# A change to a kernel

A Trainium2 kernel in raw Bass. Each change is traced through the code before it is run; then its result is given, and at the end why.

## The inputs

The reference program's inputs, by name, type and shape:

~~~text
x: float32 [2, 2048, 512]
ctx_1024: float32 [2, 77, 512]
L0_attn_W_in: float32 [1552, 512]
L0_attn_conv_w: float32 [1536, 4]
L0_attn_conv_b: float32 [1536]
L0_attn_A_param: float32 [16]
L0_attn_dt_bias: float32 [16]
L0_attn_W_out: float32 [512, 512]
L0_xattn_q_w: float32 [512, 512]
L0_xattn_q_b: float32 [512]
L0_xattn_k_w: float32 [512, 512]
L0_xattn_k_b: float32 [512]
L0_xattn_v_w: float32 [512, 512]
L0_xattn_v_b: float32 [512]
L0_xattn_o_w: float32 [512, 512]
L0_xattn_o_b: float32 [512]
L0_ffn_slot_query: float32 [1, 16, 512]
L0_ffn_d_Wq: float32 [512, 512]
L0_ffn_d_Wk: float32 [512, 512]
L0_ffn_d_Wv: float32 [512, 512]
L0_ffn_d_Wo: float32 [512, 512]
L0_ffn_d_bq: float32 [512]
L0_ffn_d_bk: float32 [512]
L0_ffn_d_bv: float32 [512]
L0_ffn_d_bo: float32 [512]
L0_ffn_c_Wq: float32 [512, 512]
L0_ffn_c_Wk: float32 [512, 512]
L0_ffn_c_Wv: float32 [512, 512]
L0_ffn_c_Wo: float32 [512, 512]
L0_ffn_c_bq: float32 [512]
L0_ffn_c_bk: float32 [512]
L0_ffn_c_bv: float32 [512]
L0_ffn_c_bo: float32 [512]
L0_ffn_e_ln_g: float32 [16, 512]
L0_ffn_e_ln_b: float32 [16, 512]
L0_ffn_e_W1: float32 [16, 512, 2048]
L0_ffn_e_b1: float32 [16, 2048]
L0_ffn_e_Wg: float32 [16, 512, 2048]
L0_ffn_e_bg: float32 [16, 2048]
L0_ffn_e_W2: float32 [16, 2048, 512]
L0_ffn_e_b2: float32 [16, 512]
~~~

## The kernel

This version passes the check below. Parts that the changes do not touch are left out, as marked.

~~~python
from contextlib import ExitStack
import concourse.bass as bass
import concourse.mybir as mybir
F32 = mybir.dt.float32
ALU = mybir.AluOpType
ACT = mybir.ActivationFunctionType
AX = mybir.AxisListType
P = 128
BATCH, SEQ, D = 2, 2048, 512
TOKENS = BATCH * SEQ
TILES = TOKENS // P
CHUNKS = SEQ // P
# ... lines 13 to 27 left out
EPS = 1e-5
SCALE = float(HD) ** -0.5
# ... lines 30 to 98 left out
def wait_later(eng, sem, value):
    if not isinstance(value, int) or value > 0:
        eng.wait_ge(sem, value)
MIXER_SEMS = ("zeros", "halo_zeros", "proj_done", "proj_out", "halo_done", "tap_done", "conv_step", "convCB", "prod_done", "convX_step", "convX",
              "b_turned", "btok_done", "x_turned", "xs_done", "scores_done", "scores_masked", "state_done",
              "state_added", "y_done", "yT_done", "out_done", "res_done", "ln_step", "stats_done", "x1_done")
# ... lines 105 to 131 left out
        last = nc.scalar.activation(conv[:, m0 + i, :], bank[:, i * BT:(i + 1) * BT], ACT.Identity, bias=convb[:, m0 + i:m0 + i + 1], scale=taps[:, m0 + i, HALO:TAPS])
# ... lines 133 to 156 left out
        last = nc.gpsimd.tensor_tensor(conv, conv, product[:, k, :, :], ALU.add)
# ... lines 158 to 411 left out
                nc.scalar.activation(hold["decay"][:], neg[:, 0, :, :].rearrange("p h c -> p c h"), ACT.Copy).then_inc(s["tables_ready"], 1)
                for q in range(3, NP):
                    take(q)
                act.wait_ge(s["rates_turned"], 1)
                nc.scalar.activation(rateT[:].rearrange("p i t -> p (i t)"), RATES[:], ACT.Copy).then_inc(s["rates_out"], 1)
                for k in range(KC):
                    act.wait_ge(s["m1_ready"], k + 1)
                    nc.scalar.activation(hold["m1"][:, k, :], M1[k][:, 0:SROWS], ACT.Copy).then_inc(s["m1_done"], 1)
            def running_sums(dve, sums, carry, out, first, before):
                def flat(x):
                    return x[:].rearrange("p b h c -> p (b h c)")
                n = BATCH * HEADS * CHUNKS
                dve.wait_ge(s["carry_steps"], first)
                nc.vector.tensor_tensor_scan(flat(carry)[:, 1:n], flat(within)[:, 0:n - 1], before[:, 0:n - 1], 0.0, ALU.mult, ALU.add).then_inc(s["carry_steps"], 1)
                dve.wait_ge(s["carry_steps"], first + 1)
                nc.vector.memset(carry[:, :, :, 0], 0.0).then_inc(s["carry_steps"], 1)
                dve.wait_ge(s["carry_steps"], first + 2)
                return nc.vector.tensor_tensor(flat(out), sums, flat(carry), ALU.add)
            @block.vector
            def _(dve):
                nc.vector.memset(within[:], 1.0).then_inc(s["carry_steps"], 1)
                dve.wait_ge(s["carry_steps"], 1)
                nc.vector.memset(within[:, :, :, 0], 0.0).then_inc(s["carry_steps"], 1)
                dve.wait_ge(s["small"], SMALL_AP)
                dve.wait_ge(s["kb_in"], 16)
                dve.wait_ge(s["k_ready"], 1)
                for i in range(GROUPS // 2):
                    gs = slice(2 * i, 2 * i + 2)
                    last = nc.vector.tensor_tensor(hold["k"][:, :, gs, :].rearrange("p b g s -> p g b s"),
                                                   bank[2 + i][:].rearrange("p (g r) -> p g r", g=2)[:, :, 0:BATCH * CTX].rearrange("p g (b s) -> p g b s", b=BATCH),
                                                   broadcast(kb[:, gs].unsqueeze(2).unsqueeze(3), [P, 2, BATCH, CTX]), ALU.add)
                last.then_inc(s["kbd_done"], 1)
                dve.wait_ge(s["vb_in"], 16)
                for b in range(BATCH):
                    dve.wait_ge(s["v_ready"], b + 1)
                    nc.vector.tensor_tensor(vtok[:, b, :], bank[4 + b][0:CTX, :], vb[:], ALU.add).then_inc(s["vtok_ready"], 1)
                for b in range(BATCH):
                    dve.wait_ge(s["softplus"], 2 * b + 1)
                    nc.vector.tensor_scalar(zrelu[:, b, :], bank[b][:], bias[:], 0.0, ALU.add, ALU.max).then_inc(s["dt_steps"], 1)
                    dve.wait_ge(s["dt_steps"], 2 * b + 1)
                    nc.vector.tensor_scalar(zrelu[:, b, :], zrelu[:, b, :], apar[:], None, ALU.mult).then_inc(s["dt_steps"], 1)
                dve.wait_ge(s["dt_steps"], 2 * BATCH)
                for i, b in enumerate((1, 0)):
                    dve.wait_ge(s["logs"], i + 1)
                    nc.vector.scalar_tensor_tensor(arow[:, b, :], zln[:, b, :], apar[:], zrelu[:, b, :], ALU.mult, ALU.add).then_inc(s["a_ready"], 1)
                for i, b in enumerate((1, 0)):
                    dve.wait_ge(s["a_turned"], i + 1)
                    nc.vector.tensor_copy(atok[:, b, :, :].rearrange("p h (q i) -> p i q h", q=QB),
                                          bank[2 + b][:].rearrange("p (i q h) -> p i q h", i=4, q=QB)[:, :, :, 0:HEADS]).then_inc(s["atok_ready"], 1)
                dve.wait_ge(s["sums1"], 1)
                running_sums(dve, bank[0][:], carry, cum, 2, bank[1][:]).then_inc(s["cum_ready"], 1)
                convolve(nc, dve, hold, NX)
                dve.wait_ge(s["sums2"], 1)
                running_sums(dve, bank[0][:], carry, cume, 4, bank[1][:]).then_inc(s["norm_steps"], 1)
                def by_head(x):
                    return x.rearrange("p (g h) c -> p c g h", g=GROUPS)
                dve.wait_ge(s["exp_ready"], 2)
                dve.wait_ge(s["norm_steps"], 1)
                nc.vector.tensor_tensor(norm[:], pos[:, 1, :, :], cume[:, 1, :, :], ALU.mult).then_inc(s["norm_steps"], 1)
                nc.vector.reciprocal(rate[:, 0, :, :].rearrange("p c (h g) -> p c g h", g=GROUPS), by_head(cume[:, 0, :, :])).then_inc(s["tables_done"], 1)
                dve.wait_ge(s["norm_steps"], 2)
                nc.vector.reciprocal(rnorm[:], norm[:]).then_inc(s["norm_steps"], 1)
                dve.wait_ge(s["norm_steps"], 3)
                nc.vector.tensor_tensor(rate[:, 1, :, :].rearrange("p c (h g) -> p c g h", g=GROUPS), by_head(pos[:, 0, :, :]),
                                        by_head(rnorm[:]), ALU.mult).then_inc(s["tables_done"], 1)
                dve.wait_ge(s["q_ready"], 1)
                for h in range(HG):
                    r = slice(h * HD, (h + 1) * HD)
                    last = nc.vector.tensor_tensor(sqbd[r, :, h, :], bank[2][r, 0:GROUPS * SLOTS].rearrange("p (g q) -> p g q", g=GROUPS),
                                                   broadcast(qb[r, :].unsqueeze(2), [HD, GROUPS, SLOTS]), ALU.add)
                last.then_inc(s["sq_ready"], 1)
                for q in range(NX + 1, NP):
                    convolve(nc, dve, hold, q)
                dve.wait_ge(s["kbias_ready"], 1)
                nc.vector.tensor_scalar(hold["kbias"][:], KBIAS[:, 0:SM], SCALE, None, ALU.mult).then_inc(s["tables_done"], 1)
LN_STEPS = 14
MAGIC = 0x5F3759DF
def norm_stats(nc, sem, x, stats):
# ... lines 490 to 497 stand in the diff
    for i in range(n):
        last = nc.vector.bn_aggr(stats[:, i, 6:8], stats[:, i, 0:6])
    last.then_inc(sem, 1)
    dve.wait_ge(sem, first + 2)
    nc.vector.tensor_tensor(var, var, stats[:, 0:n, 7:8], ALU.add).then_inc(sem, 1)
    dve.wait_ge(sem, first + 3)
# ... lines 504 to 518 stand in the diff
    return column_factors(nc, dve, sem, first, stats[:, 0, 0:6], stats)
def column_factors(nc, dve, sem, first, parts, stats):
    var, y, t, half = stats[:, 0, 8:9], stats[:, 0, 9:10], stats[:, 0, 10:11], stats[:, 0, 12:13]
    INT = mybir.dt.int32
    dve.wait_ge(sem, first + 1)
    nc.vector.memset(var, EPS)
    nc.vector.bn_aggr(stats[:, 0, 6:8], parts).then_inc(sem, 1)
    dve.wait_ge(sem, first + 2)
    nc.vector.tensor_scalar(var, var, stats[:, 0, 7:8], None, ALU.add)
    nc.vector.tensor_scalar(half, stats[:, 0, 7:8], EPS, -0.5, ALU.add, ALU.mult).then_inc(sem, 1)
    dve.wait_ge(sem, first + 3)
    nc.vector.tensor_scalar(y.bitcast(INT), var.bitcast(INT), 1, None, ALU.logical_shift_right).then_inc(sem, 1)
    dve.wait_ge(sem, first + 4)
    nc.vector.tensor_scalar(y.bitcast(INT), y.bitcast(INT), -1.0, float(MAGIC), ALU.mult, ALU.add).then_inc(sem, 1)
    for i in range(3):
        dve.wait_ge(sem, first + 5 + 2 * i)
        nc.vector.tensor_scalar(t, y, y, half, ALU.mult, ALU.mult).then_inc(sem, 1)
        dve.wait_ge(sem, first + 6 + 2 * i)
        nc.vector.tensor_scalar(y, t, 1.5, y, ALU.add, ALU.mult).then_inc(sem, 1)
    dve.wait_ge(sem, first + COLUMN_STEPS)
    return nc.vector.tensor_scalar(stats[:, 0, 11:12], stats[:, 0, 6:7], y, -1.0, ALU.mult, ALU.mult)
def layernorm(nc, dve, sem, first, x, stats, out):
    norm_stats(nc, sem, x, stats)
    norm_factors(nc, dve, sem, first, len(x), stats)
    for i in range(len(x)):
        last = nc.vector.tensor_scalar(out[i], x[i], stats[:, i, 6:7], stats[:, i, 9:10], ALU.subtract, ALU.mult)
    return last
def mixer_parts(nc, io, hold, st):
    wout = hold["wout"]
    btok = st.sb("btok", [P, D])
    xs = st.sb("xs", [P, D])
    scores = st.sb("scores", [P, HG, GROUPS, P])
    state = st.sb("state", [P, GROUPS, P])
    rateT = [st.sb(f"rateT{i}", [P, BATCH * GROUPS, P]) for i in range(2)]
    yT = st.sb("yT", [P, BATCH, D])
    xr = [st.sb(f"xr{i}", [P, BATCH, D]) for i in range(2)]
    stats = [st.sb(f"stats{i}", [P, BATCH, 12]) for i in range(2)]
    x_in = [hold["z"][:, i, :, :] for i in range(2)]
    x1 = [st.sb("x1", [P, BATCH, D]), hold["x1_spare"]]
    bank, SC = hold["banks"], hold["score_banks"]
    PROJ, BTURN, XTURN, SCORE = bank[0:2], bank[2], bank[3], [SC[:, i, :] for i in range(4)]
    STATE, Y, OUT, LAST_OUT = BTURN, XTURN, SCORE[0:2], (bank[0][:], bank[3][:])
    s = hold["mix"]
    x_arrived, x1_stored, rate_in, xT_in = st.pair("x_arrived"), st.pair("x1_stored"), st.pair("rate_in"), hold["xT_in"]
    x_v = io["x"].rearrange("(b n) d -> n b d", b=BATCH)
    x1_v = io["x1"].rearrange("(b n) d -> n b d", b=BATCH)
    rate_v = io["rates"].rearrange("(c h n) t -> c h n t", c=CHUNKS, h=HG)
    LAST = CHUNKS - 1
    LAST_PAIR = BLOCKS * NP - 1
    def load_turned(sp, b):
        sp.wait_ge(s["proj_done"], NP * (b - 1))
        sp.dma_start(hold["xT"][b % 2][:], io["xT"][:, b * BT:(b + 1) * BT].rearrange("(k p) n -> p k n", p=P)).then_inc(xT_in[b % 2], 16)
    def load_rates(sp, c):
        wait_later(sp, s["yT_done"], 2 * (c - 1))
        for h in range(HG):
            sp.dma_start(rateT[c % 2][h * HD:(h + 1) * HD, :, :], broadcast(rate_v[c, h].unsqueeze(0), [HD, BATCH * GROUPS, P])).then_inc(rate_in[c % 2], 16)
    def load_residual(sp, c):
        wait_later(sp, s["res_done"], 2 * (c - 1))
        sp.dma_start(x_in[c % 2], x_v[c * P:(c + 1) * P, :, :]).then_inc(x_arrived[c % 2], 16)
    def store(sp, c):
        sp.wait_ge(s["x1_done"], c + 1)
        sp.dma_start(x1_v[c * P:(c + 1) * P, :, :], x1[c % 2][:]).then_inc(x1_stored[c % 2], 16)
    def outputs(c):
        return OUT if c < LAST else LAST_OUT
    def project(pe, q):
        if q <= LAST_PAIR:
            project_pair(nc, pe, hold, q, PROJ[q % 2])
    def turn(pe, c):
        b, at = c // 2, (c % 2) * P
        conv = hold["conv"][b % 2]
        pe.wait_ge(s["convCB"], NCB * (b + 1))
        wait_later(pe, s["state_added"], c)
        if c < LAST:
            for g in range(GROUPS):
                last = nc.tensor.transpose(BTURN[:, g * P:(g + 1) * P], conv[:, 4 + g, at:at + P], hold["ident"][:])
            last.then_inc(s["b_turned"], 1)
        pe.wait_ge(s["convX"], NX * (b + 1))
        wait_later(pe, s["yT_done"], 2 * c)
        for g in range(GROUPS):
            last = nc.tensor.transpose(XTURN[:, g * P:(g + 1) * P], conv[:, 8 + g, at:at + P], hold["ident"][:])
        last.then_inc(s["x_turned"], 1)
    def score(pe, c):
        at, conv = (c % 2) * P, hold["conv"][c // 2 % 2]
        wait_later(pe, s["res_done"], 2 * c)
# ... lines 603 to 626 left out
    def project_out(pe, c):
        for b in range(BATCH):
# ... lines 629 to 631 left out
            last.then_inc(s["out_done"], 1)
# ... lines 633 to 641 left out
    def normalise(act, c):
        u = c % 2
        act.wait_ge(s["stats_done"], c + 1)
# ... lines 645 to 665 left out
    def rate_outputs(dve, c):
        dve.wait_ge(s["y_done"], c + 1)
        dve.wait_ge(rate_in[c % 2], 16 * HG * (c // 2 + 1))
        wait_later(dve, s["out_done"], 2 * c)
        for b in range(BATCH):
            nc.vector.tensor_tensor(yT[:, b, :], Y[:], rateT[c % 2][:, b * GROUPS:(b + 1) * GROUPS, :].rearrange("p g t -> p (g t)"), ALU.mult).then_inc(s["yT_done"], 1)
    def residual(dve, c):
# ... lines 673 to 675 left out
        for b in range(BATCH):
            dve.wait_ge(s["out_done"], 2 * c + b + 1)
            nc.vector.tensor_tensor(xr[u][:, b, :], outputs(c)[b], x_in[u][:, b, :], ALU.add).then_inc(s["res_done"], 1)
    def norm(dve, c):
        u = c % 2
        dve.wait_ge(s["res_done"], 2 * c + 2)
        wait_later(dve, s["x1_done"], c - 1)
        norm_stats(nc, s["ln_step"], [xr[u][:, b, :] for b in range(BATCH)], stats[u])
        norm_factors(nc, dve, s["ln_step"], LN_STEPS * c, BATCH, stats[u])
        nc.vector.scalar_tensor_tensor(stats[u][:, :, 11:12], stats[u][:, :, 6:7], -1.0, stats[u][:, :, 9:10], ALU.mult, ALU.mult).then_inc(s["stats_done"], 1)
# ... lines 686 to 716 left out
        first = mixer_parts(nc, io, hold, mt)
# ... lines 718 to 721 left out
def cross_rows(nc, io, hold, ring, ring_in, st, first, slots, combine):
# ... lines 723 to 746 left out
    stats, last_stats = both[:, :, 6:19], both[:, 0, 0:12]
# ... lines 748 to 752 left out
    s = st.sems("ob_in", "zeros", "mix_turned", "x1T_done", "q_done", "qT_done", "sc_done", "masked", "top_done", "shifted", "exp_done",
                "den_done", "rden_done", "normed", "pr_turned", "prT_done", "av_done", "yT_done", "o_done", "x1b_done",
                "res_done", "ln_step", "stats_done", "x2_done", "x2_turned", "x2T_done", "slot_sc", "slot_step", "slot_shift", "slot_alpha", "slot_exp", "slot_sum",
                "slot_turned", "sp_prT_done", "z_done", "z_added")
    x1_in, x2_stored, x2T_stored = st.pair("x1_in"), st.pair("x2_stored"), st.pair("x2T_stored")
    LAST = TILES - 1
# ... lines 759 to 811 left out
    def project_out(pe, t):
        pe.wait_ge(s["yT_done"], t + 1)
        if isinstance(t, int) and t == 0:
            pe.wait_ge(mix["res_done"], BATCH * CHUNKS)
# ... lines 816 to 820 left out
        if at_end(t):
            for j, bank in enumerate((TO, AV)):
                for k in range(KC):
                    last = nc.tensor.matmul(bank[:, 0:2 * P], yT[:, k, :], wo[:, k, 2 * j * P:2 * (j + 1) * P], start=(k == 0), stop=(k == KC - 1))
                last.then_inc(s["o_done"], 1)
# ... lines 826 to 828 left out
        last.then_inc(s["o_done"], 1)
# ... lines 830 to 868 left out
    def weigh_tokens(pe, t, u):
        pe.wait_ge(s["sp_prT_done"], t + 1)
        for m, to in enumerate((TOK, TO)):
            if m == 0:
                pe.wait_ge(s["x1T_done"], min(t + 4, TILES) if isinstance(t, int) else t + 4)
            else:
                pe.wait_ge(s["res_done"], min(t + 2, TILES) if isinstance(t, int) else t + 2)
# ... lines 876 to 909 left out
    def scale_rows(act, t, u, half):
        act.wait_ge(s["stats_done"], t + 1)
# ... lines 912 to 916 left out
    def scale_last_half(dve):
        dve.wait_ge(s["stats_done"], TILES)
# ... lines 919 to 930 left out
    def take_yT(act, t):
        act.wait_ge(s["av_done"], t + 1)
        wait_later(act, s["o_done"], t)
# ... lines 934 to 955 left out
        first = 3 * t
# ... lines 957 to 987 left out
    def residual(dve, t, u):
        dve.wait_ge(s["o_done"], t + 1)
        dve.wait_ge(s["x1b_done"], t + 1)
        wait_later(dve, s["x2_done"], t)
        nc.vector.tensor_tensor(xr[:], TO[:], x1b[u][:], ALU.add).then_inc(s["res_done"], 1)
    def norm(dve, t):
        dve.wait_ge(s["res_done"], t + 1)
        norm_column(nc, dve, s["ln_step"], COLUMN_STEPS * t, xr[:], stats).then_inc(s["stats_done"], 1)
    def norm_last(dve, u):
        first = COLUMN_STEPS * LAST
        dve.wait_ge(s["x1b_done"], TILES)
        dve.wait_ge(s["x2_done"], LAST)
        dve.wait_ge(s["ln_step"], first)
        for j, (bank, done) in enumerate(((TO, s["ln_step"]), (AV, s["res_done"]))):
            cols = slice(2 * j * P, 2 * (j + 1) * P)
            dve.wait_ge(s["o_done"], TILES + j)
            nc.vector.tensor_tensor(xr[:, cols], bank[:, 0:2 * P], x1b[u][:, cols], ALU.add).then_inc(done, 1)
            dve.wait_ge(done, first + 1 if j == 0 else TILES)
            nc.vector.bn_stats(last_stats[:, 6 * j:6 * j + 6], xr[:, cols]).then_inc(s["ln_step"], 1)
        column_factors(nc, dve, s["ln_step"], first + 2, last_stats[:], stats).then_inc(s["stats_done"], 1)
    def add_bias(pool, t, u, half):
        pool.wait_ge(x1_in[u], 16 * (half + 1))
        wait_later(pool, s["res_done"], t - 1)
# ... lines 1011 to 1014 left out
    def tiles(eng, body):
# ... lines 1016 to 1018 left out
        def loop(first, end, b):
            with eng.Fori(first // 2, end // 2) as i:
# ... lines 1021 to 1033 left out
    with nc.Block() as block:
        @block.sync
        def _(sp):
# ... lines 1037 to 1076 left out
            sp.wait_ge(s["res_done"], TILES)
# ... lines 1078 to 1283 left out
        def _(pool):
# ... lines 1285 to 1291 left out
            def step(t, u, half, seq):
# ... lines 1293 to 1295 left out
                if isinstance(t, int) and t == 0:
                    pool.wait_ge(mix["res_done"], BATCH * CHUNKS)
# ... lines 1298 to 1300 left out
            pool.wait_ge(s["o_done"], TILES + 1)
# ... lines 1302 to 1308 left out
def expert_parts(nc, io, hold, ring, ring_in, st):
# ... lines 1310 to 1340 left out
    stats = d.sb([P, 16])
# ... lines 1342 to 1357 left out
    s = st.sems("dbv_in", "rows_in", "small_w_in", "kv_w_in", "cwq_in", "cwo_in", "zeros", "consts", "rsum_done", "zn_done", "shares_done",
                "znT_done", "znT_last", "slots_pe", "aoT_act", "rows_dve", "o_step", "ln_step", "hm_done", "up_done", "silu_done", "gu_done",
# ... lines 1360 to 1391 left out
    def wait_done(eng, e):
        if not isinstance(e, int) or e > 0:
            eng.wait_ge(unit_used[slot_of(UNITS - 1, e - 1)], uses(UNITS - 1, e - 1) + 1)
    def expert(pe, e, u, half):
        first = isinstance(e, int) and e == 0
# ... lines 1397 to 1458 left out
    def experts(eng, body):
        for e in range(EXTRA_AT[-1] // UNITS + 1):
            body(e, e % 2, e // 2)
        with eng.Fori(EXTRA_AT[-1] // UNITS // 2 + 1, EXPERTS // 2 - 1) as i:
# ... lines 1463 to 1582 left out
    def multiply(pe):
# ... lines 1584 to 1591 left out
        for i in range(2):
            keep_busy(pe, 4)
            pe.wait_ge(s["ln_step"], (2, 4)[i])
# ... lines 1595 to 1688 left out
    def normalise(dve):
        INT = mybir.dt.int32
        mean, var, off, spread, half, y, t, middle = (stats[:, i:i + 1] for i in (6, 7, 8, 9, 10, 11, 12, 13))
# ... lines 1692 to 1702 left out
        nc.vector.tensor_tensor(o[:], WO[:, 0:P], slot, ALU.add).then_inc(s["ln_step"], 1)
        dve.wait_ge(s["ln_step"], 1)
        nc.vector.bn_stats(stats[:, 0:6], o[:]).then_inc(s["o_step"], 1)
        dve.wait_ge(s["o_step"], 2)
        nc.vector.bn_aggr(stats[:, 6:8], stats[:, 0:6]).then_inc(s["ln_step"], 1)
        dve.wait_ge(s["slots_pe"], AVERAGED + 1)
        nc.vector.tensor_tensor(off, mean, bank[7][:, 0:1], ALU.subtract).then_inc(s["ln_step"], 1)
        nc.vector.tensor_copy(middle, bank[7][:, 0:1]).then_inc(s["o_step"], 1)
        dve.wait_ge(s["ln_step"], 3)
        nc.vector.scalar_tensor_tensor(spread, off, off, var, ALU.mult, ALU.add).then_inc(s["ln_step"], 1)
        dve.wait_ge(s["o_step"], 3)
        nc.vector.scalar_tensor_tensor(centred, o[:], middle, ln_g, ALU.subtract, ALU.mult).then_inc(s["o_step"], 1)
        dve.wait_ge(s["slots_pe"], AVERAGED + 2)
        nc.vector.tensor_scalar(half, bank[7][:, 1:2], EPS, -0.5, ALU.add, ALU.mult)
        nc.vector.tensor_scalar(t, bank[7][:, 1:2], EPS, None, ALU.add).then_inc(s["ln_step"], 1)
        dve.wait_ge(s["ln_step"], 5)
        nc.vector.tensor_scalar(y.bitcast(INT), t.bitcast(INT), 1, None, ALU.logical_shift_right).then_inc(s["ln_step"], 1)
        dve.wait_ge(s["ln_step"], 6)
        nc.vector.tensor_scalar(y.bitcast(INT), y.bitcast(INT), -1.0, float(MAGIC), ALU.mult, ALU.add).then_inc(s["ln_step"], 1)
        for i in range(3):
            dve.wait_ge(s["ln_step"], 7 + 2 * i)
            nc.vector.tensor_scalar(t, y, y, half, ALU.mult, ALU.mult).then_inc(s["ln_step"], 1)
            dve.wait_ge(s["ln_step"], 8 + 2 * i)
            nc.vector.tensor_scalar(y, t, 1.5, y, ALU.add, ALU.mult).then_inc(s["ln_step"], 1)
        dve.wait_ge(s["ln_step"], 13)
        dve.wait_ge(s["o_step"], 4)
        nc.vector.scalar_tensor_tensor(h, centred, y, ln_b, ALU.mult, ALU.add).then_inc(s["rows_dve"], 1)
        nc.vector.tensor_tensor(o[:], o[:], b2, ALU.add)
        dve.wait_ge(s["slots_pe"], H_TURNED)
        turned = bank[6][:, 0:KC * ROWS]
        nc.vector.tensor_tensor(hm[0][:], turned.rearrange("p (k r) -> p k r", k=KC), broadcast(pick[:, 0:1, :], [P, KC, ROWS]), ALU.mult).then_inc(s["hm_done"], 1)
        nc.vector.tensor_copy(hT[:].rearrange("p k r -> p (k r)"), turned).then_inc(s["rows_dve"], 1)
        dve.wait_ge(s["rows_dve"], HT_DONE)
        def step(e, u, half):
            if not (isinstance(e, int) and e == EXPERTS - 1):
                masked(dve, e + 1, 1 - u)
            combine_up(dve, e)
        experts(dve, step)
        wait_done(dve, EXPERTS)
        nc.vector.tensor_copy(y4, bank[3][:]).then_inc(s["tail_dve"], 1)
        dve.wait_ge(s["tail_pe"], O_TURNED)
        dve.wait_ge(s["hm_done"], EXPERTS)
        nc.vector.tensor_copy(oT[:].rearrange("p k r -> p (k r)"), bank[5][:, 0:KC * ROWS]).then_inc(s["tail_dve"], 1)
        dve.wait_ge(s["tail_pe"], V4_DONE)
        nc.vector.tensor_copy(v4[:], bank[7][:]).then_inc(s["tail_dve"], 1)
        dve.wait_ge(s["small_w_in"], 4 * 16)
        dve.wait_ge(s["zeros"], 8)
        for src, dst, bias_, ready in ((bank[4], kbd, cbk, K_DONE), (bank[5], vbd, cbv, V_DONE)):
            dve.wait_ge(s["tail_pe"], ready)
            for hh in range(HG):
                r = slice(hh * HD, (hh + 1) * HD)
                last = nc.vector.tensor_tensor(dst[r, :, :, hh, :], src[r, 0:GROUPS * ROWS].rearrange("p (g b q) -> p g b q", g=GROUPS, b=BATCH),
                                               broadcast(bias_[r, :].unsqueeze(2).unsqueeze(3), [HD, GROUPS, BATCH, SLOTS]), ALU.add)
            last.then_inc(s["tail_dve"], 1)
    def take_values(dve, b):
        for i in range(b * SM, (b + 1) * SM):
            dve.wait_ge(s["tail_pe"], VO_DONE + i + 1)
            nc.vector.scalar_tensor_tensor(hold["vo"][:, b, i % SM, :], cbo[:], 1.0 / HEADS, bank[VO_BANKS[i]][:],
                                           ALU.mult, ALU.add).then_inc(s["vo_out"], 1)
    return dict(fetch_half_unit=fetch_half_unit, wait_ring=wait_ring, fetch_extra=fetch_extra, fetch_rows=fetch_rows, fetch_biases=fetch_biases, stream=stream, spread_bias=spread_bias, constants=constants,
                clear=clear, turn_tokens=turn_tokens, output_bias=output_bias, multiply=multiply, value_outputs=value_outputs,
                take_tokens=take_tokens, activate=activate_all, invert_sums=invert_sums, divide_tokens=divide_tokens, divide_earlier=divide_earlier,
                add_last=add_last, take_last_tokens=take_last_tokens, normalise=normalise, take_values=take_values, keep_busy=keep_busy,
                tail_act=s["tail_act"], tail_dve=s["tail_dve"], vo_out=s["vo_out"], counts=(M2_OUT, KB_OUT, VBD_DONE))
T2 = 2
def fetch_turned(sp, io, hold, i, u):
    sp.dma_start(hold["x2T"][u][:].rearrange("p t k n -> p t (k n)"),
                 io["x2T"].rearrange("(t p) n -> p t n", p=P)[:, bass.ds(i * T2, T2), :]).then_inc(hold["x2T_in"][u], 16)
def fetch_tokens(sp, io, hold, i, u):
    sp.dma_start(hold["x2"][u][:], io["x2"].rearrange("(t p) n -> p t n", p=P)[:, bass.ds(i * T2, T2), :]).then_inc(hold["x2_in"][u], 16)
def combine_parts(nc, io, hold, st):
    room = Place(hold["space"], A_AT, C_AT - D)
    STEPS = TILES // T2
    PER_SEQ = STEPS // BATCH
    x2T, x2, x2T_in, x2_in = hold["x2T"], hold["x2"], hold["x2T_in"], hold["x2_in"]
    sc = [room.sb([P, T2, SROWS]) for i in range(2)]
    pr = [room.sb([P, T2, SROWS]) for i in range(2)]
    top = [room.sb([P, T2 * HEADS]) for i in range(2)]
    den = room.sb([P, T2 * HEADS])
    rden = [room.sb([P, T2 * HEADS]) for i in range(2)]
    prT = [room.sb([P, T2, SM, P]) for i in range(2)]
    xr = [room.sb([P, T2, D]) for i in range(2)]
    stats = [room.sb([P, T2, 12]) for i in range(2)]
    out = [room.sb([P, T2, D]) for i in range(2)]
# ... lines 1787 to 1793 stand in the diff
    out_v = io["out"].rearrange("(t p) n -> p t n", p=P)
    x2_v = io["x2"].rearrange("(t p) n -> p t n", p=P)
    def load_turned(sp, i, u):
        wait_later(sp, s["sc_done"], i - 1)
        fetch_turned(sp, io, hold, i, u)
    def load_tokens(sp, i, u):
        wait_later(sp, s["res_done"], i - 1)
        fetch_tokens(sp, io, hold, i, u)
    def store(sp, i, u):
        sp.wait_ge(s["out_done"], i + 1)
        sp.dma_start(out_v[:, bass.ds(i * T2, T2), :], out[u][:]).then_inc(stored[u], 16)
    def score(pe, i, u, half, b):
        pe.wait_ge(x2T_in[u], 16 * (half + 1))
        wait_later(pe, s["sc_out"], i - 1)
        for j in range(T2):
            for k in range(KC):
                last = nc.tensor.matmul(SCORES[u][:, j * SROWS:(j + 1) * SROWS], x2T[u][:, j, k, :], hold["m2"][:, b, k, :],
                                        start=(k == 0), stop=(k == KC - 1))
        last.then_inc(s["sc_done"], 1)
    def turn(pe, i, u):
        pe.wait_ge(s["normed"], i + 1)
        wait_later(pe, s["prT_done"], i - 1)
        for j in range(T2):
            for m in range(SM):
                at = (j * SM + m) * P
                last = nc.tensor.transpose(TURNED[u][:, at:at + P], pr[u][:, j, m * P:(m + 1) * P], hold["ident"][:])
        last.then_inc(s["pr_turned"], 1)
    def at_end(i):
        return isinstance(i, int) and i >= LAST - 1
    def add_tokens(pe, i, u):
        pe.wait_ge(s["last_tokens"], 2 * 16)
        pe.wait_ge(s["res_done"], i - 1)
        for j in range(T2):
            nc.tensor.matmul(OUT[u][j][:], hold["ident"][:], last_x2[u][:, j, :], start=True, stop=False)
    def sums(i, u, j):
        return OUT[u][j][:] if at_end(i) else xr[u][:, j, :]
    def project_out(pe, i, u, b):
        if at_end(i):
            add_tokens(pe, i, u)
        pe.wait_ge(s["prT_done"], i + 1)
        wait_later(pe, s["res_done"], i - 1)
        for j in range(T2):
            for m in range(SM):
                last = nc.tensor.matmul(OUT[u][j][:], prT[u][:, j, m, :], hold["vo"][:, b, m, :], start=(m == 0 and not at_end(i)), stop=(m == SM - 1))
            last.then_inc(s["o_done"], 1)
    def take_scores(dve, i, u, b):
        dve.wait_ge(s["sc_done"], i + 1)
        wait_later(dve, s["shifted"], i - 1)
        nc.vector.scalar_tensor_tensor(sc[u][:], SCORES[u][:].rearrange("p (t r) -> p t r", t=T2), SCALE,
                                       broadcast(hold["kb2"][:, b, :, :].rearrange("p g r -> p (g r)").unsqueeze(1), [P, T2, SROWS]),
                                       ALU.mult, ALU.add).then_inc(s["sc_out"], 1)
        dve.wait_ge(s["sc_out"], i + 1)
        nc.vector.tensor_reduce(top[u][:], sc[u][:].rearrange("p t (h q) -> p (t h) q", q=SLOTS), AX.X, ALU.max).then_inc(s["top_done"], 1)
    def denominators(dve, i, u):
        dve.wait_ge(s["exp_done"], i + 1)
        nc.vector.tensor_reduce(den[:], pr[u][:].rearrange("p t (h q) -> p (t h) q", q=SLOTS), AX.X, ALU.add).then_inc(s["den_done"], 1)
        dve.wait_ge(s["den_done"], i + 1)
        wait_later(dve, s["normed"], i - 1)
        nc.vector.reciprocal(rden[u][:], den[:]).then_inc(s["rden_done"], 1)
    def residual(dve, i, u, half):
        wait_later(dve, s["out_done"], i - 1)
        if at_end(i):
            for j in range(T2):
                dve.wait_ge(s["o_done"], T2 * i + j + 1)
                last = nc.vector.bn_stats(stats[u][:, j, 0:6], sums(i, u, j))
            last.then_inc(s["ln_step"], 1)
            return
        dve.wait_ge(x2_in[u], 16 * (half + 1))
        for j in range(T2):
            dve.wait_ge(s["o_done"], T2 * i + j + 1)
            last = nc.vector.tensor_tensor(xr[u][:, j, :], OUT[u][j][:], x2[u][:, j, :], ALU.add)
        last.then_inc(s["res_done"], 1)
        dve.wait_ge(s["res_done"], i + 1)
        norm_stats(nc, s["ln_step"], [xr[u][:, j, :] for j in range(T2)], stats[u])
# ... lines 1868 to 1875 stand in the diff
        act.wait_ge(s["shifted"], i + 1)
        nc.scalar.activation(pr[u][:], pr[u][:], ACT.Exp).then_inc(s["exp_done"], 1)
    def take_turned(act, i, u):
        act.wait_ge(s["pr_turned"], i + 1)
# ... lines 1880 to 1886 stand in the diff
        last.then_inc(s["out_done"], 1)
    def softmax_shift(pool, i, u):
        pool.wait_ge(s["top_done"], i + 1)
        wait_later(pool, s["pr_turned"], i - 1)
        nc.gpsimd.tensor_tensor(pr[u][:].rearrange("p t (h q) -> p (t h) q", q=SLOTS), sc[u][:].rearrange("p t (h q) -> p (t h) q", q=SLOTS),
                                broadcast(top[u][:].unsqueeze(2), [P, T2 * HEADS, SLOTS]), ALU.subtract).then_inc(s["shifted"], 1)
    def softmax_norm(pool, i, u):
        pool.wait_ge(s["rden_done"], i + 1)
        nc.gpsimd.tensor_tensor(pr[u][:].rearrange("p t (h q) -> p (t h) q", q=SLOTS), pr[u][:].rearrange("p t (h q) -> p (t h) q", q=SLOTS),
                                broadcast(rden[u][:].unsqueeze(2), [P, T2 * HEADS, SLOTS]), ALU.mult).then_inc(s["normed"], 1)
    def steps(eng, body):
        def alone(*ts):
            for i in ts:
                body(i, i % 2, i // 2, lambda d, i=i: (i + d) // PER_SEQ)
        def loop(first, end, b):
            with eng.Fori(first // 2, end // 2) as p:
                for u in (0, 1):
                    body(2 * p + u, u, p, lambda d: b)
        alone(0, 1)
        loop(2, PER_SEQ - 2, 0)
        alone(PER_SEQ - 2, PER_SEQ - 1)
        loop(PER_SEQ, STEPS - 4, 1)
        alone(*range(STEPS - 4, STEPS))
    def before(i, n):
        return not isinstance(i, int) or i >= n
    def ahead(i, n):
        return not isinstance(i, int) or i + n <= LAST
    def feed(sp, slots):
        load_turned(sp, 2, 0)
        def step(i, u, half, seq):
            if ahead(i, 3):
                load_turned(sp, i + 3, 1 - u)
            if ahead(i, 3):
                load_tokens(sp, i + 1, 1 - u)
            if isinstance(i, int) and i == PER_SEQ - 2:
                slots["wait_ring"](sp)
                for w in range(2):
                    sp.dma_start(last_x2[w][:], x2_v[:, (LAST - 1 + w) * T2:(LAST + w) * T2, :]).then_inc(s["last_tokens"], 16)
            if before(i, 1):
                store(sp, i - 1, 1 - u)
        steps(sp, step)
        sp.wait_ge(s["out_done"], STEPS)
        sp.dma_start(out_v[:, LAST * T2, :], out[1][:, 0, :]).then_inc(stored[1], 16)
        sp.wait_ge(s["last_done"], 1)
        sp.dma_start(out_v[:, LAST * T2 + 1, :], out[1][:, 1, :]).then_inc(stored[1], 16)
        for u in range(2):
            sp.wait_ge(stored[u], 16 * (STEPS // 2 + u))
    def start(pe, slots):
        m2_out, kb_out, vbd_done = slots["counts"]
        pe.wait_ge(slots["tail_act"], m2_out)
        score(pe, 0, 0, 0, 0)
        pe.wait_ge(slots["tail_dve"], vbd_done)
        score(pe, 1, 1, 0, 0)
        slots["value_outputs"](pe)
        turn(pe, 0, 0)
    def multiply(pe, slots):
        def step(i, u, half, seq):
            if ahead(i, 2):
                score(pe, i + 2, u, half + 1, seq(2))
            if isinstance(i, int) and i < BATCH:
                pe.wait_ge(slots["vo_out"], (i + 1) * SM)
            project_out(pe, i, u, seq(0))
            if ahead(i, 1):
                turn(pe, i + 1, 1 - u)
        steps(pe, step)
    def activate(act):
        exponents(act, 0, 0)
        exponents(act, 1, 1)
        take_turned(act, 0, 0)
        def step(i, u, half, seq):
            if ahead(i, 2):
                exponents(act, i + 2, u)
            if ahead(i, 1):
                take_turned(act, i + 1, 1 - u)
            if isinstance(i, int) and LAST - 2 <= i <= LAST - 1:
                normalise(act, i - 1, 1 - u, (i - 1) // 2)
            if not (isinstance(i, int) and LAST - 3 <= i <= LAST - 2):
                normalise(act, i, u, half)
        steps(act, step)
    def normalise_all(dve, slots):
        dve.wait_ge(slots["tail_act"], slots["counts"][1])
        take_scores(dve, 0, 0, 0)
        denominators(dve, 0, 0)
        take_scores(dve, 1, 1, 0)
        slots["take_values"](dve, 0)
        denominators(dve, 1, 1)
        slots["take_values"](dve, 1)
        def step(i, u, half, seq):
            if ahead(i, 2) and not (isinstance(i, int) and i == LAST - 2):
                take_scores(dve, i + 2, u, seq(2))
            if isinstance(i, int) and i == LAST - 2:
                denominators(dve, i + 2, u)
            residual(dve, i, u, half)
# ... lines 1980 to 1993 stand in the diff
            softmax_shift(pool, i, i)
            softmax_norm(pool, i, i)
        def step(i, u, half, seq):
# ... lines 1997 to 2002 stand in the diff
    with Stage(nc, "all") as keep:
        ring = keep.sb("ring", [P, UNITS, UNIT])
        ring_in = [nc.alloc_semaphore(f"ring_in{i}") for i in range(UNITS)]
        hold = dict(
            arena=ring[:].rearrange("p u n -> p (u n)"),
            ident=keep.sb("ident", [P, P]),
            tri=keep.sb("tri", [P, P]),
            kbias=keep.sb("kbias", [P, SM]),
            top=keep.sb("top", [P, BATCH, SM]),
            sum=keep.sb("sum", [P, BATCH, SM]),
            z=keep.sb("z", [P, BATCH, SM, D]),
            dwv=keep.sb("dwv", [P, KC, D]),
            dwo=keep.sb("dwo", [P, KC, D]),
            space=keep.sb("space", [P, SPACE]),
            slot_w_in=nc.alloc_semaphore("slot_w_in"),
        )
        space = hold["space"]
        free = ring[:, UNITS - EXTRA, :]
        n = T2 * D
        hold["x2T"] = [shaped(free[:, i * n:(i + 1) * n], [P, T2, KC, P]) for i in range(2)]
        hold["x2"] = [shaped(free[:, (2 + i) * n:(3 + i) * n], [P, T2, D]) for i in range(2)]
        hold["x2T_in"], hold["x2_in"] = keep.pair("x2T_in"), keep.pair("x2_in")
        second = ring[:, UNITS - EXTRA + 1, :]
        hold["last_x2"] = [shaped(second[:, i * n:(i + 1) * n], [P, T2, D]) for i in range(2)]
        late = space[:, C_AT:C_AT + UNIT]
        n = BATCH * KC * SROWS
        hold["m2"] = shaped(late[:, 0:n], [P, BATCH, KC, SROWS])
        hold["vo"] = shaped(late[:, n:n + BATCH * SM * D], [P, BATCH, SM, D])
        with Stage(nc, "att") as att:
            d = Place(space, D_AT, SPACE)
            hold["o_w"] = d.sb([P, KC, D])
            hold["v"] = d.sb([CTX, BATCH, D])
            hold["mask"] = d.sb([P, CTX])
            hold["k"] = d.sb([P, BATCH, GROUPS, CTX])
            hold["rows_at"] = d.at
            d.sb([P, 4 * D])
            hold["m1"] = d.sb([P, KC, SROWS])
            hold["tiles_at"] = d.at
            hold["q_w"] = Place(space, B_AT, B_AT + UNIT).sb([P, KC, D])
            hold["qbias"] = Place(space, SPACE - 238 - GROUPS, SPACE - 238).sb([P, GROUPS])
            hold["cross_in"] = att.sem("cross_in")
            with Stage(nc, "mxw") as mxw:
                a = Place(space, A_AT, A_AT + UNIT)
                hold["win"] = Place(space, B_AT + UNIT // 2, D_AT).sb([P, KC, CONV])
                hold["wout"] = a.sb([P, KC, D])
                hold["x1_spare"] = a.sb([P, BATCH, D])
                hold["taps"] = a.sb([P, CT, TAPS])
                hold["convb"] = a.sb([P, CT])
                hold["decay"] = a.sb([P, CHUNKS, HEADS])
                hold["xT"] = [shaped(hold["arena"][:, XT_AT + i * KC * BT:XT_AT + (i + 1) * KC * BT], [P, KC, BT]) for i in range(2)]
                hold["conv"] = [shaped(hold["arena"][:, at:at + CT * BT], [P, CT, BT]) for at in (CONV0_AT, CONV1_AT)]
                hold["proj"] = [shaped(hold["arena"][:, at:at + CT * PROJ_W], [P, CT, PROJ_W]) for at in (PROJ0_AT, PROJ1_AT)]
                hold["product"] = [w[:].rearrange("p k n -> p (k n)")[:, 0:HALO * 2 * BT].rearrange("p (k m t) -> p k m t", k=HALO, m=2) for w in (hold["dwv"], hold["dwo"])]
                hold["xT_in"] = mxw.pair("xT_in")
                hold["mixer_in"] = mxw.sem("mixer_in")
                hold["mix"] = mxw.sems(*MIXER_SEMS)
                hold["banks"] = mxw.banks(4)
                hold["score_banks"] = mxw.stack.enter_context(nc.psum_tensor("mix_scores", [P, HG, 512], F32))
                tables_stage(nc, io, hold)
                tokens_stage(nc, io, hold, ring, ring_in)
INPUTS = {"conv_w": "L0_attn_conv_w", "conv_b": "L0_attn_conv_b", "A_param": "L0_attn_A_param", "dt_bias": "L0_attn_dt_bias",
          "q_w": "L0_xattn_q_w", "q_b": "L0_xattn_q_b", "k_w": "L0_xattn_k_w", "k_b": "L0_xattn_k_b", "v_w": "L0_xattn_v_w",
          "v_b": "L0_xattn_v_b", "o_w": "L0_xattn_o_w", "o_b": "L0_xattn_o_b"}
for _n in ("d_Wq", "d_Wv", "d_Wo", "d_bq", "d_bk", "d_bv", "c_Wk", "c_Wv", "c_Wo", "c_bq", "c_bk", "c_bv", "c_bo",
           "e_W1", "e_b1", "e_Wg", "e_bg", "e_W2"):
    INPUTS[_n] = "L0_ffn_" + _n
def kernel(**inputs):
    import concourse.bacc as bacc
    import numpy as np
    from concourse.bass_utils import run_bass_kernel_spmd
    x = np.asarray(inputs["x"]).reshape(TOKENS, D)
    arrays = {name: np.ascontiguousarray(inputs[of]) for name, of in INPUTS.items()}
    arrays["x"] = np.ascontiguousarray(x)
    arrays["xT"] = np.ascontiguousarray(x.T)
    arrays["ctxT"] = np.ascontiguousarray(np.asarray(inputs["ctx_1024"]).reshape(BATCH * CTX, D).T)
    arrays["WinT"] = np.ascontiguousarray(np.asarray(inputs["L0_attn_W_in"]).T)
    arrays["WoutT"] = np.ascontiguousarray(np.asarray(inputs["L0_attn_W_out"]).T)
    slot = np.asarray(inputs["L0_ffn_slot_query"]).reshape(SLOTS, D)
    rows = [slot] + [np.broadcast_to(np.asarray(inputs["L0_ffn_" + n]), (SLOTS, D)) for n in ("d_bo", "e_ln_g", "e_ln_b")] + [np.asarray(inputs["L0_ffn_e_b2"]).reshape(SLOTS, D)]
# ... lines 2082 to 2099 left out
~~~

## The check

Each version is built for the chip and then run in the instruction-level simulator with its race detector on. The run must end, and the outputs must be finite and agree with the reference within bounds. A version can fail by a data race, a semaphore race, a deadlock, NaN or inf, wrong values, a read of memory that it has not written, or a refusal by the build. The simulator fills memory that was never written with NaN and refuses most reads of bytes that still belong to an earlier tile. The race detector takes semaphore waits and drains, with what follows from them, as order. Queue order serves between TensorE's matmuls and transposes, except in the row-tile case below; on another engine it does not order a compute instruction's write after an earlier compute instruction's read, whatever the distance. It also counts as data races, when nothing orders them, two engines on one PSUM bank and 32-partition quadrant, reads included; two matmuls from different row tiles of one tiling mode into one bank and quadrant; and two Pool instructions in which different Q7 cores both read or both write the same 16 partitions, the cores being counted from each operand's start partition. A wait on an engine's compute instruction covers its earlier compute instructions. Most reads of SBUF or PSUM bytes last written under another tensor's name are refused, padding included.

## Change 1, to the kernel above

~~~diff
--- before.py
+++ after.py
@@ -490,8 +490,8 @@
     for i in range(len(x)):
         last = nc.vector.bn_stats(stats[:, i, 0:6], x[i])
     last.then_inc(sem, 1)
-def norm_factors(nc, dve, sem, first, n, stats):
-    var, y, t = stats[:, 0:n, 8:9], stats[:, 0:n, 9:10], stats[:, 0:n, 10:11]
+def norm_guess(nc, dve, sem, first, n, stats):
+    var, y = stats[:, 0:n, 8:9], stats[:, 0:n, 9:10]
     INT = mybir.dt.int32
     dve.wait_ge(sem, first + 1)
     nc.vector.memset(var, EPS)
@@ -504,15 +504,18 @@
     nc.vector.tensor_scalar(y.bitcast(INT), var.bitcast(INT), 1, None, ALU.logical_shift_right).then_inc(sem, 1)
     dve.wait_ge(sem, first + 4)
     nc.vector.tensor_scalar(y.bitcast(INT), y.bitcast(INT), -1.0, float(MAGIC), ALU.mult, ALU.add).then_inc(sem, 1)
+def norm_factors(nc, dve, sem, first, n, stats):
+    var, y, t = stats[:, 0:n, 8:9], stats[:, 0:n, 9:10], stats[:, 0:n, 10:11]
+    norm_guess(nc, dve, sem, first, n, stats)
     for i in range(3):
-        dve.wait_ge(sem, first + 5 + 3 * i)
+        dve.wait_ge(sem, first + GUESS_STEPS + 3 * i)
         nc.vector.tensor_tensor(t, y, y, ALU.mult).then_inc(sem, 1)
-        dve.wait_ge(sem, first + 6 + 3 * i)
+        dve.wait_ge(sem, first + GUESS_STEPS + 1 + 3 * i)
         nc.vector.scalar_tensor_tensor(t, t, -0.5, var, ALU.mult, ALU.mult).then_inc(sem, 1)
-        dve.wait_ge(sem, first + 7 + 3 * i)
-        last = nc.vector.scalar_tensor_tensor(y, t, 1.5, y, ALU.add, ALU.mult)
-        last.then_inc(sem, 1)
+        dve.wait_ge(sem, first + GUESS_STEPS + 2 + 3 * i)
+        nc.vector.scalar_tensor_tensor(y, t, 1.5, y, ALU.add, ALU.mult).then_inc(sem, 1)
     dve.wait_ge(sem, first + LN_STEPS)
+GUESS_STEPS = 5
 COLUMN_STEPS = 11
 def norm_column(nc, dve, sem, first, x, stats):
     nc.vector.bn_stats(stats[:, 0, 0:6], x).then_inc(sem, 1)
@@ -1787,7 +1790,7 @@
     bank = hold["all_banks"]
     SCORES, TURNED, OUT = (bank[4], bank[5]), (bank[2], bank[3]), ((bank[7], bank[6]), (bank[0], bank[1]))
     s = st.sems("sc_done", "sc_out", "top_done", "shifted", "exp_done", "den_done", "rden_done", "normed", "pr_turned", "prT_done",
-                "o_done", "res_done", "ln_step", "stats_done", "out_done", "last_done", "last_tokens")
+                "o_done", "res_done", "ln_step", "stats_done", "out_done", "last_done", "last_tokens", "late_step", "late_done")
     stored = st.pair("stored")
     last_x2 = hold["last_x2"]
     LAST = STEPS - 1
@@ -1868,8 +1871,28 @@
     def factors(dve, i, u):
         norm_factors(nc, dve, s["ln_step"], LN_STEPS * i, T2, stats[u])
         nc.vector.scalar_tensor_tensor(stats[u][:, :, 11:12], stats[u][:, :, 6:7], -1.0, stats[u][:, :, 9:10], ALU.mult, ALU.mult).then_inc(s["stats_done"], 1)
+    def factors_last(dve, u):
+        norm_factors(nc, dve, s["ln_step"], LN_STEPS * (LAST - 1) + GUESS_STEPS, T2, stats[u])
+        nc.vector.scalar_tensor_tensor(stats[u][:, :, 11:12], stats[u][:, :, 6:7], -1.0, stats[u][:, :, 9:10], ALU.mult, ALU.mult).then_inc(s["stats_done"], 1)
+    def factors_late(pool, u):
+        mean, var, y, t, off = (stats[u][:, :, i:i + 1] for i in (6, 8, 9, 10, 11))
+        pool.wait_ge(s["ln_step"], LN_STEPS * (LAST - 1) + GUESS_STEPS)
+        nc.gpsimd.tensor_scalar(var, var, -0.5, None, ALU.mult).then_inc(s["late_step"], 1)
+        for i in range(3):
+            pool.wait_ge(s["late_step"], 1 + 4 * i)
+            nc.gpsimd.tensor_tensor(t, y, y, ALU.mult).then_inc(s["late_step"], 1)
+            pool.wait_ge(s["late_step"], 2 + 4 * i)
+            nc.gpsimd.tensor_tensor(t, t, var, ALU.mult).then_inc(s["late_step"], 1)
+            pool.wait_ge(s["late_step"], 3 + 4 * i)
+            nc.gpsimd.tensor_scalar(t, t, 1.5, None, ALU.add).then_inc(s["late_step"], 1)
+            pool.wait_ge(s["late_step"], 4 + 4 * i)
+            nc.gpsimd.tensor_tensor(y, t, y, ALU.mult).then_inc(s["late_step"], 1)
+        pool.wait_ge(s["late_step"], 13)
+        nc.gpsimd.tensor_tensor(off, mean, y, ALU.mult).then_inc(s["late_step"], 1)
+        pool.wait_ge(s["late_step"], 14)
+        nc.gpsimd.tensor_scalar(off, off, -1.0, None, ALU.mult).then_inc(s["late_done"], 1)
     def scale_last(dve, u):
-        dve.wait_ge(s["stats_done"], STEPS)
+        dve.wait_ge(s["stats_done"], LAST)
         dve.wait_ge(stored[u], 16 * (STEPS // 2 - 1))
         nc.vector.tensor_scalar(out[u][:, 1, :], sums(LAST, u, 1), stats[u][:, 1, 6:7], stats[u][:, 1, 9:10], ALU.subtract, ALU.mult).then_inc(s["last_done"], 1)
     def exponents(act, i, u):
@@ -1880,7 +1903,10 @@
         wait_later(act, s["o_done"], T2 * (i - 1))
         nc.scalar.activation(prT[u][:].rearrange("p t m r -> p (t m r)"), TURNED[u][:], ACT.Copy).then_inc(s["prT_done"], 1)
     def normalise(act, i, u, half):
-        act.wait_ge(s["stats_done"], i + 1)
+        if isinstance(i, int) and i == LAST - 1:
+            act.wait_ge(s["late_done"], 1)
+        else:
+            act.wait_ge(s["stats_done"], i if isinstance(i, int) and i == LAST else i + 1)
         wait_later(act, stored[u], 16 * half)
         for j in range(T2 if not (isinstance(i, int) and i == LAST) else 1):
             last = nc.scalar.activation(out[u][:, j, :], sums(i, u, j), ACT.Identity, bias=stats[u][:, j, 11:12], scale=stats[u][:, j, 9:10])
@@ -1980,14 +2006,19 @@
             if isinstance(i, int) and i == LAST - 3:
                 denominators(dve, i + 2, u)
                 take_scores(dve, i + 3, 1 - u, seq(3))
+            if isinstance(i, int) and i == LAST:
+                factors_last(dve, u)
+                scale_last(dve, u)
+                return
+            if isinstance(i, int) and i == LAST - 1:
+                norm_guess(nc, dve, s["ln_step"], LN_STEPS * i, T2, stats[u])
+                return
             if isinstance(i, int) and LAST - 3 <= i <= LAST - 2:
                 factors(dve, i, u)
                 return
             factors(dve, i, u)
             if ahead(i, 2):
                 denominators(dve, i + 2, u)
-            if isinstance(i, int) and i == LAST:
-                scale_last(dve, u)
         steps(dve, step)
     def shift(pool):
         for i in (0, 1):
@@ -1997,6 +2028,8 @@
             if ahead(i, 2):
                 softmax_shift(pool, i + 2, u)
                 softmax_norm(pool, i + 2, u)
+            if isinstance(i, int) and i == LAST - 1:
+                factors_late(pool, u)
         steps(pool, step)
     return dict(feed=feed, start=start, multiply=multiply, activate=activate, normalise=normalise_all, shift=shift)
 def decoder_layer(nc, io):
~~~

### Trace

1. Hunks in order.
   - `norm_factors` is split. `norm_guess` holds the first five counts of `sem`; `norm_factors` calls it and then runs the three rounds. `GUESS_STEPS = 5` is new.
   - Two semaphores are added, `late_step` and `late_done`.
   - `factors_last` (DVE, stats[1]) and `factors_late` (Pool, stats[0], columns 6 and 8 to 11) are new. `scale_last` now waits `stats_done` >= LAST.
   - ACT's `normalise` waits on `late_done` for LAST - 1 and on `stats_done` >= 15 for LAST.
   - DVE's step takes separate branches for LAST - 1 and LAST.
   - Pool's step calls `factors_late(pool, u)` at LAST - 1.

2. Is the split the same code for the other callers? The body of `norm_guess` is memset and bn_aggr (count 2), the add (3), the shift (4) and MAGIC (5). It uses `var` and `y` only, so dropping `t` there leaves no undefined name. The rounds wait first + 5, 6, 7, then 8, 9, 10, then 11, 12, 13, and end at 14 = LN_STEPS. These are the old numbers. The removed `last` was used only for its own increment. `GUESS_STEPS` is a module name read at call time, so its place below the function does no harm. The mixer's calls are unchanged.

3. `ln_step` in the combine stage. TILES = 32 and T2 = 2, so STEPS = 16 and LAST = 15. Steps 0 to 13 each add 14, giving 196. At step 14, `residual` takes the `at_end` branch and its bn_stats makes 197. `norm_guess` with first = 196 waits 197, 198, 199 and 200, and ends at 201. At step 15, bn_stats makes 202. `factors_last` has first = 14 * 14 + 5 = 201, so `norm_guess` waits 202, which is exactly this bn_stats, and the rounds end at 215. The closing wait is 201 + 14 = 215. A middle trip such as i = 8 keeps first = 112.

4. Can a different increment satisfy Pool's `pool.wait_ge(s["ln_step"], 201)`? DVE issues MAGIC (201) and then bn_stats of step 15 (202) with no wait on 201 between them. Both increments come from one engine, and the Trainium skill's PSUM page calls the VectorE queue strict FIFO. With engine-attached updates firing at completion, the 201st increment is MAGIC's. A higher value still covers it, since the check says a wait on an instruction covers the engine's earlier ones. No other engine increments `ln_step` here.

5. `stats_done`. Steps 0 to 13 give 14, step 14 gives none, and `factors_last` gives the fifteenth. `scale_last` waits 15, and `normalise` for LAST waits i = 15. `normalise(13)` waits 14. A wait for 16 would have hung; none is printed in this stage.

6. `late_step` by hand. The scaling of `var` gives 1. Round 0 waits 1, 2, 3, 4 and leaves 5. Round 1 waits 5 to 8 and leaves 9. Round 2 waits 9 to 12 and leaves 13. The product into `off` waits 13 and gives 14; the negation waits 14 and raises `late_done`. Each Pool instruction waits for the previous one, so reads after writes and in-place reuse of `t` and `y` are ordered. Every operand starts at partition 0, so the Q7 cores map to the same partitions.

7. Is the arithmetic right? `var` becomes -0.5v, t = y*y, t = -0.5*v*y*y, t + 1.5, and y = t*y: the Newton step DVE ran. off = -(mean*y), as column 11 needs. `y` holds float bits after the integer guess and Pool reads it as fp32. Column 6 comes from bn_aggr and column 8 from the add, both before 201. Column 10 is written before it is read, and column 11 before the final in-place product. All operands are fp32 in SBUF (`room.sb`), which GpSimd can reach; elementwise arithmetic there is slower but legal.

8. Pool's writes against ACT's older reads of stats[0]. `normalise(12)` reads columns 9 and 11 of that buffer. DVE's `residual(14)` has `wait_later(dve, s["out_done"], i - 1)`, that is 13, which counts normalise 0 to 12. Pool's wait for 201 follows from DVE instructions issued after that wait, so the writes are ordered. DVE's older reads of columns 6 and 9 at step 12 are covered too: ACT waited `stats_done` 13 before `normalise(12)`, and that leads to the same `out_done`.

9. Does DVE touch stats[0] while Pool works? Step 15 has u = 1, so bn_stats, `factors_last` and `scale_last` all use stats[1]. For stats[1], `residual(15)` waits `out_done` >= 14, which covers `normalise(13)` and, through its `stats_done` wait, DVE's own reads at step 13.

10. PSUM banks. `normalise(14)` reads OUT[0], banks 7 and 6. DVE's bn_stats of step 14 read them too, but ACT now waits `late_done`, which follows 201, which follows 197. During that read DVE may run bn_stats of step 15 on banks 0 and 1: different banks. `normalise(15)` reads bank 0 after `stats_done` 15, hence after bn_stats on that bank. `scale_last` reads bank 1 only. PE's matmuls of step 15 target banks 0 and 1, and DVE waits `o_done` 31 and 32; bank 0 is read after 31 and bank 1 is filled by 32.

11. Deadlock? Pool serves softmax 15 in step 13, before it blocks in `factors_late`. At its step 14 ACT runs `take_turned(15)`, `normalise(13)` and `normalise(14)` in that order, so `out_done` 14 is reached before the `late_done` wait and `residual(15)` is not held by Pool. DVE's guess for 14 needs only `o_done` 29 and 30 and `out_done` 13. No cycle remains. DVE at steps 14 and 15 loses no other work: `ahead(14, 2)` and `ahead(15, 2)` are false, so the returns skip no `denominators`.

12. Output buffers. `normalise(14)` waits stored[0] >= 16 * 7, from stores 0, 2, ..., 12. `scale_last` waits stored[1] >= 112. The store of step 14 waits `out_done` 15, and the final halves wait `out_done` 16 and `last_done`. `out_done` still gets one increment per step from ACT.

13. Two more semaphores count towards the 256 on the core, of which some are reserved. The allocation and release helpers are left out, so the total cannot be formed.

14. Weighing. The riskiest new access is Pool's write of columns 9 and 11 of stats[0] after ACT read them in `normalise(12)`. It is closed by `out_done` >= 13 in `residual(14)` followed by `pool.wait_ge(s["ln_step"], LN_STEPS * (LAST - 1) + GUESS_STEPS)`. All counts agree, and no bank or buffer is shared unordered. Some risk remains in the unseen semaphore total and the Pool form of tensor_scalar. The forecast is that the version should pass.

Verdict before the run: it passes the check (chance of passing: 90 in 100).

### Result

The version passed the check. It also gave the right result on a Trainium2 chip.

## Why change 1 passed

A near version was refused by the build:

~~~text
AssertionError: tensor_scalar on nc.gpsimd: op0=logical_shift_right and op1=bypass must each be one of bypass, add, subtract, mult, max, min, is_equal, is_gt, is_ge, is_le, is_lt, the Pool engine's TENSOR_SCALAR op set (neuron-cc: NCC_IXCG966 "Instruction engine check failed (Pool)"; a bit-vector op pair is a Vector-engine-only form there, NCC_IBIR766). not_equal and the bit-vector ops run on nc.vector.tensor_scalar; divide, pow, mod and abs_max on neither engine's tensor_scalar
  line 1915, in alone: body(i, i % 2, i // 2, lambda d, i=i: (i + d) // PER_SEQ)
  line 2021, in step: factors_late(pool, u)
[cut]
~~~

From that version to this one (the hunks that bear on the fault; one other is left out):

~~~diff
--- before.py
+++ after.py
@@ -491,30 +491,30 @@
         last = nc.vector.bn_stats(stats[:, i, 0:6], x[i])
     last.then_inc(sem, 1)
-def norm_means(nc, dve, sem, first, n, stats):
+def norm_guess(nc, dve, sem, first, n, stats):
+    var, y = stats[:, 0:n, 8:9], stats[:, 0:n, 9:10]
+    INT = mybir.dt.int32
     dve.wait_ge(sem, first + 1)
+    nc.vector.memset(var, EPS)
     for i in range(n):
         last = nc.vector.bn_aggr(stats[:, i, 6:8], stats[:, i, 0:6])
     last.then_inc(sem, 1)
+    dve.wait_ge(sem, first + 2)
+    nc.vector.tensor_tensor(var, var, stats[:, 0:n, 7:8], ALU.add).then_inc(sem, 1)
+    dve.wait_ge(sem, first + 3)
+    nc.vector.tensor_scalar(y.bitcast(INT), var.bitcast(INT), 1, None, ALU.logical_shift_right).then_inc(sem, 1)
+    dve.wait_ge(sem, first + 4)
+    nc.vector.tensor_scalar(y.bitcast(INT), y.bitcast(INT), -1.0, float(MAGIC), ALU.mult, ALU.add).then_inc(sem, 1)
 def norm_factors(nc, dve, sem, first, n, stats):
-    nc.vector.memset(stats[:, 0:n, 8:9], EPS)
-    norm_means(nc, dve, sem, first, n, stats)
-    dve.wait_ge(sem, first + 2)
-    inverse_roots(dve, nc.vector, sem, first + 2, n, stats)
-def inverse_roots(eng, ops, sem, first, n, stats):
     var, y, t = stats[:, 0:n, 8:9], stats[:, 0:n, 9:10], stats[:, 0:n, 10:11]
-    INT = mybir.dt.int32
-    ops.tensor_tensor(var, var, stats[:, 0:n, 7:8], ALU.add).then_inc(sem, 1)
-    eng.wait_ge(sem, first + 1)
-    ops.tensor_scalar(y.bitcast(INT), var.bitcast(INT), 1, None, ALU.logical_shift_right).then_inc(sem, 1)
-    eng.wait_ge(sem, first + 2)
-    ops.tensor_scalar(y.bitcast(INT), y.bitcast(INT), -1.0, float(MAGIC), ALU.mult, ALU.add).then_inc(sem, 1)
+    norm_guess(nc, dve, sem, first, n, stats)
     for i in range(3):
-        eng.wait_ge(sem, first + 3 + 3 * i)
-        ops.tensor_tensor(t, y, y, ALU.mult).then_inc(sem, 1)
-        eng.wait_ge(sem, first + 4 + 3 * i)
-        ops.scalar_tensor_tensor(t, t, -0.5, var, ALU.mult, ALU.mult).then_inc(sem, 1)
-        eng.wait_ge(sem, first + 5 + 3 * i)
-        ops.scalar_tensor_tensor(y, t, 1.5, y, ALU.add, ALU.mult).then_inc(sem, 1)
-    eng.wait_ge(sem, first + LN_STEPS - 2)
+        dve.wait_ge(sem, first + GUESS_STEPS + 3 * i)
+        nc.vector.tensor_tensor(t, y, y, ALU.mult).then_inc(sem, 1)
+        dve.wait_ge(sem, first + GUESS_STEPS + 1 + 3 * i)
+        nc.vector.scalar_tensor_tensor(t, t, -0.5, var, ALU.mult, ALU.mult).then_inc(sem, 1)
+        dve.wait_ge(sem, first + GUESS_STEPS + 2 + 3 * i)
+        nc.vector.scalar_tensor_tensor(y, t, 1.5, y, ALU.add, ALU.mult).then_inc(sem, 1)
+    dve.wait_ge(sem, first + LN_STEPS)
+GUESS_STEPS = 5
 COLUMN_STEPS = 11
 def norm_column(nc, dve, sem, first, x, stats):
@@ -1873,12 +1873,23 @@
         nc.vector.scalar_tensor_tensor(stats[u][:, :, 11:12], stats[u][:, :, 6:7], -1.0, stats[u][:, :, 9:10], ALU.mult, ALU.mult).then_inc(s["stats_done"], 1)
     def factors_last(dve, u):
-        norm_factors(nc, dve, s["ln_step"], LN_STEPS * (LAST - 1) + 2, T2, stats[u])
+        norm_factors(nc, dve, s["ln_step"], LN_STEPS * (LAST - 1) + GUESS_STEPS, T2, stats[u])
         nc.vector.scalar_tensor_tensor(stats[u][:, :, 11:12], stats[u][:, :, 6:7], -1.0, stats[u][:, :, 9:10], ALU.mult, ALU.mult).then_inc(s["stats_done"], 1)
     def factors_late(pool, u):
-        pool.wait_ge(s["ln_step"], LN_STEPS * (LAST - 1) + 2)
-        nc.gpsimd.memset(stats[u][:, :, 8:9], EPS).then_inc(s["late_step"], 1)
-        pool.wait_ge(s["late_step"], 1)
-        inverse_roots(pool, nc.gpsimd, s["late_step"], 1, T2, stats[u])
-        nc.gpsimd.scalar_tensor_tensor(stats[u][:, :, 11:12], stats[u][:, :, 6:7], -1.0, stats[u][:, :, 9:10], ALU.mult, ALU.mult).then_inc(s["late_done"], 1)
+        mean, var, y, t, off = (stats[u][:, :, i:i + 1] for i in (6, 8, 9, 10, 11))
+        pool.wait_ge(s["ln_step"], LN_STEPS * (LAST - 1) + GUESS_STEPS)
+        nc.gpsimd.tensor_scalar(var, var, -0.5, None, ALU.mult).then_inc(s["late_step"], 1)
+        for i in range(3):
+            pool.wait_ge(s["late_step"], 1 + 4 * i)
+            nc.gpsimd.tensor_tensor(t, y, y, ALU.mult).then_inc(s["late_step"], 1)
+            pool.wait_ge(s["late_step"], 2 + 4 * i)
+            nc.gpsimd.tensor_tensor(t, t, var, ALU.mult).then_inc(s["late_step"], 1)
+            pool.wait_ge(s["late_step"], 3 + 4 * i)
+            nc.gpsimd.tensor_scalar(t, t, 1.5, None, ALU.add).then_inc(s["late_step"], 1)
+            pool.wait_ge(s["late_step"], 4 + 4 * i)
+            nc.gpsimd.tensor_tensor(y, t, y, ALU.mult).then_inc(s["late_step"], 1)
+        pool.wait_ge(s["late_step"], 13)
+        nc.gpsimd.tensor_tensor(off, mean, y, ALU.mult).then_inc(s["late_step"], 1)
+        pool.wait_ge(s["late_step"], 14)
+        nc.gpsimd.tensor_scalar(off, off, -1.0, None, ALU.mult).then_inc(s["late_done"], 1)
     def scale_last(dve, u):
         dve.wait_ge(s["stats_done"], LAST)
@@ -2001,5 +2012,5 @@
                 return
             if isinstance(i, int) and i == LAST - 1:
-                norm_means(nc, dve, s["ln_step"], LN_STEPS * i, T2, stats[u])
+                norm_guess(nc, dve, s["ln_step"], LN_STEPS * i, T2, stats[u])
                 return
             if isinstance(i, int) and LAST - 3 <= i <= LAST - 2:
~~~

The place most likely to break was moving the inverse square root of step 14 to Pool. The message states the deciding rule: Pool's `tensor_scalar` takes only a listed op set, and `logical_shift_right` is outside it. The near version handed all of `inverse_roots` to `nc.gpsimd`, shift included, and the build refused it inside `factors_late`.

Here `norm_guess` keeps the shift and the `MAGIC` line on `nc.vector`. In `factors_late`, `nc.gpsimd.tensor_scalar` uses only `ALU.mult` and `ALU.add`, both listed. The near version's `scalar_tensor_tensor` on Pool is also gone, split into listed-op instructions; whether the build would have refused it was not run.

The handoff count moved with the split. Step 14 starts at 196, bn_stats makes 197 and `norm_guess` ends at 201, which Pool waits for as `LN_STEPS * (LAST - 1) + GUESS_STEPS`. `factors_last` starts from the same 201. The bn_stats of step 15, in `residual`, makes 202, and `factors_last` ends at 215.

Pool's overwriting of stats[0] is held behind ACT's older reads by `wait_later(dve, s["out_done"], i - 1)`, which is 13 at step 14, ahead of the DVE chain to 201. Each Pool step then waits for the one before on `late_step`, up to 14.

The trace in hindsight. The forecast was right. Step 3 decided the counts (196, 197, 201, 202, 215) and step 8 the reuse of stats[0]; both recount correctly. One statement is false: step 1 gives `norm_guess` the first five counts of `sem`, but the first is the bn_stats in `norm_stats`, and `norm_guess` makes counts 2 to 5, as step 2 has it. The later counts do not rest on it. Step 7 closed operand legality with "slower but legal" and never tested the ops against a Pool op set, so that part was a guess, and step 14 kept it open as "the Pool form of tensor_scalar". The result settles it: mult and add build there. It also settles the semaphore total that step 13 could not form because the helpers are left out.

To carry over. When arithmetic moves from the Vector engine to Pool, check each ALU op of a `tensor_scalar` against Pool's own `tensor_scalar` set, bit shifts first, and then recount the semaphore value at which the work is handed over.
